# A change to a kernel

A Trainium2 kernel in raw Bass. Each change is traced through the code before it is run; then its result is given, and at the end why.

## The inputs

The reference program's inputs, by name, type and shape:

~~~text
L0_attn_x: float32 [16, 256, 128]
L0_attn_phazor_init_re: float32 [128]
L0_attn_phazor_init_im: float32 [128]
L0_attn_phazor_angle: float32 [128]
L0_attn_ln_minus_ln_phazor_abs: float32 [128]
L0_attn_last_conv_re: float32 [128]
L0_attn_last_conv_im: float32 [128]
L0_attn_ln_phazor_scale: float32 [128]
L0_ffn_router: float32 [128, 8]
L0_ffn_experts_gate: float32 [8, 128, 64]
L0_ffn_experts_up: float32 [8, 128, 64]
L0_ffn_experts_down: float32 [8, 64, 128]
L0_ffn_shared_gate: float32 [128, 128]
L0_ffn_shared_up: float32 [128, 128]
L0_ffn_shared_down: float32 [128, 128]
L1_attn_gamma: float32 [128]
L1_attn_w_q: float32 [128, 1024]
L1_attn_w_kv: float32 [128, 2048]
L1_attn_null_kv: float32 [16, 4, 64]
L1_attn_q_scale: float32 [64]
L1_attn_k_scale: float32 [64]
L1_attn_w_out: float32 [1024, 128]
L1_ffn_router_w: float32 [128, 4]
L1_ffn_router_b: float32 [4]
L1_ffn_load_balancer: float32 [4]
L1_ffn_sw_w1: float32 [128, 512]
L1_ffn_sw_w3: float32 [128, 512]
L1_ffn_sw_w2: float32 [512, 128]
L1_ffn_me_eq_w: float32 [128, 128]
L1_ffn_me_eq_b: float32 [128]
L1_ffn_me_wv: float32 [128, 128]
L1_ffn_me_bv: float32 [128]
L1_ffn_me_wo: float32 [128, 128]
L1_ffn_me_bo: float32 [128]
L1_ffn_me_c1w: float32 [128, 256]
L1_ffn_me_c1b: float32 [256]
L1_ffn_me_c2w: float32 [256, 128]
L1_ffn_me_c2b: float32 [128]
L1_ffn_ce_syn_w: float32 [128, 128]
L1_ffn_ce_syn_b: float32 [128]
L1_ffn_ce_wv: float32 [128, 128]
L1_ffn_ce_bv: float32 [128]
L1_ffn_ce_wo: float32 [128, 128]
L1_ffn_ce_bo: float32 [128]
L1_ffn_ce_n1g: float32 [128]
L1_ffn_ce_n1b: float32 [128]
L1_ffn_ce_f1w: float32 [128, 256]
L1_ffn_ce_f1b: float32 [256]
L1_ffn_ce_f2w: float32 [256, 128]
L1_ffn_ce_f2b: float32 [128]
L1_ffn_ce_n2g: float32 [128]
L1_ffn_ce_n2b: float32 [128]
L1_ffn_ce_gen_w: float32 [128, 128]
L1_ffn_ce_gen_b: float32 [128]
L1_ffn_ml_w1: float32 [128, 512]
L1_ffn_ml_b1: float32 [512]
L1_ffn_ml_w2: float32 [512, 128]
L1_ffn_ml_b2: float32 [128]
~~~

## The kernel

This version passes the check below. Parts that the changes do not touch are left out, as marked.

~~~python
from contextlib import ExitStack
import numpy as np
from concourse import mybir
F32 = mybir.dt.float32
F32R = mybir.dt.float32r
I32 = mybir.dt.int32
U32 = mybir.dt.uint32
ALU = mybir.AluOpType
ACT = mybir.ActivationFunctionType
AX_X = mybir.AxisListType.X
P = 128
EPS = 1e-5
# ... lines 13 to 119 left out
a_scores.0 f_out.3 a_scores.1 a_mix.0 a_mix.1 a_mix.2 a_scores.2 a_mix.3 a_oT.0 a_scores.3 a_mix.4 a_oT.1 a_mix.5
# ... lines 121 to 124 left out
f_stats.0 f_stats.1 a_ss.0.0 f_apply.0 f_apply.1 a_ss.0.1 a_ss.1.0 a_u.0.0 f_route f_ce a_u.0.1 f_hid.0 f_ce_apply a_ss.1.1 f_hid.1 a_u.1.0
a_u.1.1 a_ss.2.0 f_pick a_ss.2.1 f_hid.2 a_null a_u.2.0 f_ce2 a_ss.3.0 a_u.2.1 a_ss.3.1 f_hid.3 a_u.3.0 a_u.3.1
f_ce2_apply f_out.0 a_nexp f_out.1 f_out.2 a_mix.0 f_out.3 a_mix.1 a_mix.2 a_mix.3 a_mix.4 a_mix.5 a_mix.6 a_mix.7
a_mix.8 a_mix.9 a_mix.10 a_mix.11 a_mix.12 a_mix.13 f_end_stats a_mix.14 a_mix.15 f_end a_o.0 a_o.1 a_end.0 a_end.1
""",
    "ACT": """
a_m.0 a_m.1 f_turn.0 f_turn.1 f_sw.0 f_pick f_me.0 a_t.0 f_sw.1 a_m.2 f_ceT a_v.0 f_sw.2 f_relu.0 f_relu.1 a_t.1 a_m.3 f_sw.3
a_v.1 a_t.2 f_ml.0 f_ml.1 f_ml.2 a_t.3 f_me.1 a_v.2 f_ml.3 f_ce2T a_v.3 a_scores.0 a_nexp a_scores.1 a_scores.2
# ... lines 133 to 136 left out
f_stats.0 f_stats.1 a_ss.0.0 a_ss.0.1 a_ss.1.0 f_ce a_ss.1.1 f_ce_apply a_ss.2.0 a_ss.2.1 a_ss.3.0 a_ss.3.1 f_ce2 f_bias
a_scores.0 a_scores.1 a_scores.2 a_scores.3 a_scores.4 a_scores.5 a_scores.6 a_scores.7 a_keep f_end_stats a_o.0 a_o.1
""",
# ... lines 140 to 157 stand in the diff
    def __init__(self, sem, per):
        self.sem, self.per = sem, per
    def at(self, g, n=None):
        return g * self.per + (self.per if n is None else n)
class Norm:
    def __init__(self, sb, signal, name, more=0, twice=False):
# ... lines 164 to 167 left out
        self.steps = signal(name + "_steps", 13 + more)
        self.rooted = signal(name + "_rooted", 1)
        self.scale, self.add = (1.0 + EPS, EPS * EPS) if twice else (1.0, EPS)
class HalfNorm:
    def __init__(self, sb, signal, name, more=0, twice=False):
        self.six = sb(name + "_six", [P, 4, 6])
        self.mv = sb(name + "_mv", [P, 4, 2])
        self.var = sb(name + "_var", [P, 4])
        self.rstd = sb(name + "_rstd", [P, 4])
        self.steps = [signal(f"{name}_steps{h}", 7 + more) for h in range(2)]
        self.rooted = [signal(f"{name}_rooted{h}", 1) for h in range(2)]
        self.scale, self.add = (1.0 + EPS, EPS * EPS) if twice else (1.0, EPS)
def program(nc, a, out):
    x = a["L0_attn_x"]
    B, L, D = x.shape
    SEQ = 2
    G = B // SEQ
    T = SEQ * L // P
    N = T * P
    H, DH, NULLS = 16, 64, 2
# ... lines 188 to 191 left out
    J1 = I1 // P
    E1 = a["L1_ffn_router_w"].shape[1]
# ... lines 194 to 196 left out
    MID = P // 2 - 1
    STEEP = 2
    LOW = 32
    with ExitStack() as ctx:
        def sb(name, shape, dt=F32):
            return ctx.enter_context(nc.sbuf_tensor(name, shape, dt))
        def sem(name):
            return ctx.enter_context(nc.semaphore(name))
        def signal(name, per):
            return Signal(sem(name), per)
        bank = [ctx.enter_context(nc.psum_tensor(f"bank{i}", [P, 512], F32)) for i in range(8)]
# ... lines 208 to 244 left out
        w_sw1 = sb("w_sw1", [P, I1])
        w_sw3 = sb("w_sw3", [P, I1])
        w_sw2 = sb("w_sw2", [P, J1, P])
        w_me = sb("w_me", [P, 2 * P])
# ... lines 249 to 251 left out
        w_gen = sb("w_gen", [P, P])
        w_ml1 = sb("w_ml1", [P, I1])
        w_ml2 = sb("w_ml2", [P, J1, P])
        b_me = sb("b_me", [P, 2])
        b_f1 = sb("b_f1", [P, 2])
        b_ml = sb("b_ml", [P, J1])
# ... lines 258 to 263 left out
        x1 = sb("x1", [P, T, D])
        x2n = sb("x2n", [P, T, D])
        x2 = sb("x2", [P, T, D])
        x3 = sb("x3", [P, T, D])
        x4 = sb("x4", [P, T, D])
        x4m = sb("x4m", [P, T, D])
        xlT = split_weight("xlT", N)
        xaT = split_weight("xaT", N)
        xmT = sb("xmT", [P, N])
        conv = sb("conv", [P, 4, N])
        tanh1 = sb("tanh1", [P, N])
        tanh0 = sb("tanh0", [P, N])[:]
        ce_rows = sb("ce_rows", [P, T, D])
        ce_T = x4m[:].rearrange("p t d -> p (t d)")
# ... lines 278 to 308 left out
        pick1 = sb("pick1", [P, 2, T, 8])
# ... lines 310 to 317 left out
        hid_sw = [mixed_flat[:, j, :] for j in range(4)]
        hid_me = [mixed_flat[:, 4 + j, :] for j in range(2)]
# ... lines 320 to 326 stand in the diff
                 "nz", "theta", "r", "gate", "gamma", "qs", "ks", "eq_b", "me_bv", "me_bo", "syn_b",
                 "ce_bv", "n1b", "n2b", "n1g", "n2g"]
        col = {n: vec[:, i:i + 1] for i, n in enumerate(vlist)}
# ... lines 330 to 375 left out
        pool_made = sem("pool_made")
# ... lines 377 to 382 left out
        w0_rest = sem("w0_rest")
        w0_made = sem("w0_made")
        alibi_made = sem("alibi_made")
# ... lines 386 to 390 left out
        nk_rooted = sem("nk_rooted")
        raw_made = sem("raw_made")
# ... lines 393 to 398 stand in the diff
        stored = signal("stored", 16)
        n_x = Norm(sb, signal, "n_x")
        n_y = Norm(sb, signal, "n_y", more=1)
        n_l = Norm(sb, signal, "n_l")
        n_d = HalfNorm(sb, signal, "n_d", more=1)
        n_a = HalfNorm(sb, signal, "n_a", twice=True)
        n_o = HalfNorm(sb, signal, "n_o", more=1)
        n_m = HalfNorm(sb, signal, "n_m")
# ... lines 407 to 412 stand in the diff
                for k in range(2 if s[0] == "a_v" else 4)]
        USES = len(ring)
# ... lines 415 to 456 left out
        f_cols = signal("f_cols", 2)
        f_pick = signal("f_pick", 10 + 2 * T)
        f_coefd = signal("f_coefd", 1)
        f_gap = signal("f_gap", 1)
        f_gu = signal("f_gu", J1)
        f_tanh = signal("f_tanh", J1)
        f_hid = signal("f_hid", 2 * J1)
        f_me = signal("f_me", 2)
        f_meg = signal("f_meg", 2)
        f_ml = signal("f_ml", J1)
        f_mlg = signal("f_mlg", J1)
        f_ce = signal("f_ce", 4)
        f_ced = signal("f_ced", 3)
        f_res = signal("f_res", 2)
        f_cec = signal("f_cec", 2)
        f_r = signal("f_r", 2)
# ... lines 473 to 484 stand in the diff
            return slice(2 * h * P, 2 * h * P + 2 * P)
        def rows3(ap):
# ... lines 487 to 489 left out
        POOL_SLOPE = POOL_SEL + 6 + H
        POOL_FILLED = POOL_SLOPE + 8
        ACT_MADE = 17
        block = ctx.enter_context(nc.Block())
        def play(steps, S, **group):
            for name, *rest in S:
                if name.lower() in steps:
                    steps[name.lower()](*([] if name[0] == "s" else [group[name[0]]]), *rest)
        def plan(name, steps):
            play(steps, table(PROLOGUE[name]), e=0, l=0, E=1)
            play(steps, table(FIRST[name]), e=2, l=1, a=0)
            for i in range(1, G - 2):
                play(steps, table(MIDDLE[name]), e=i + 2, l=i + 1, a=i, f=i - 1)
            play(steps, table(LAST_L[name]), l=G - 1, a=G - 2, f=G - 3)
# ... lines 504 to 509 left out
        def first(g):
            return known(g) and g == 0
        xv = x.rearrange("(g s) (b p) d -> g p (s b) d", s=SEQ, p=P)
        ov = out.rearrange("(g s) (b p) d -> g p (s b) d", s=SEQ, p=P)
# ... lines 514 to 553 left out
        def _(sp):
            def load_x(g):
                sp.wait_ge(n_y.steps.sem, n_y.steps.at(g - 1))
                sp.dma_start(xin[:], xv[g]).then_inc(x_loaded.sem, 16)
            def store(g):
                sp.wait_ge(n_f.steps.sem, n_f.steps.at(g))
                sp.dma_start(ov[g], x4[:]).then_inc(stored.sem, 16)
            sp.sem_inc(stored.sem, stored.per)
            sp.sem_inc(x_loaded.sem, x_loaded.per)
            for name, v in (("lnabs", "L0_attn_ln_minus_ln_phazor_abs"), ("scale", "L0_attn_ln_phazor_scale"),
# ... lines 564 to 566 left out
                sp.dma_start(col[name], column(a[v])).then_inc(loaded0, 16)
            for dst, src in loads2:
                sp.dma_start(dst, src, allow_slow_non_contiguous=True).then_inc(loaded2, 16)
            for dst, src in loads3:
                sp.dma_start(dst, src, allow_slow_non_contiguous=True).then_inc(loaded3, 16)
            load_x(1)
            load_x(2)
            for i in range(1, G - 2):
                load_x(i + 2)
# ... lines 576 to 583 stand in the diff
            def made_by(i):
                n[0] += 1
                i.then_inc(pool_made, 1)
# ... lines 587 to 589 left out
            pool.wait_ge(pool_made, n[0])
# ... lines 591 to 593 left out
            def s_sel():
                made_by(pool.memset(sel_f, 0.0))
                for r in range(2):
                    pool.wait_ge(pool_made, n[0])
                    made_by(pool.memset(sel_f[LOW * r:LOW * r + E0, :], 1.0))
                for r in range(2):
                    sel_r = sel_f[LOW * r:LOW * r + E0, :]
                    pool.wait_ge(pool_made, n[0])
                    made_by(pool.affine_select(out=sel_r, in_=sel_r, compare_op=ALU.is_ge, fill=0.0, base=0,
                                               pattern=[[1, HID0]], channel_multiplier=-(HID0 // E0)))
                for r in range(2):
                    sel_r = sel_f[LOW * r:LOW * r + E0, :]
                    pool.wait_ge(pool_made, n[0])
                    made_by(pool.affine_select(out=sel_r, in_=sel_r, compare_op=ALU.is_ge, fill=0.0, base=HID0 // E0 - 1,
                                               pattern=[[-1, HID0]], channel_multiplier=HID0 // E0))
                pool.wait_ge(pool_made, n[0])
# ... lines 610 to 638 left out
            def root(norm):
                def step(g):
                    pool.wait_ge(norm.steps.sem, norm.steps.at(g, 9))
                    pool.tensor_tensor(norm.rstd[:], norm.var[:], minus_half[:, 0:4], ALU.pow).then_inc(norm.rooted.sem, 1)
                return step
            def half_root(norm):
                def step(g, h):
                    pool.wait_ge(norm.steps[h].sem, norm.steps[h].at(g, 5))
                    pool.tensor_tensor(norm.rstd[:, 2 * h:2 * h + 2], norm.var[:, 2 * h:2 * h + 2], minus_half[:, 0:2],
                                       ALU.pow).then_inc(norm.rooted[h].sem, 1)
                return step
# ... lines 650 to 657 left out
            def keep_x2(g):
                for h in range(2):
                    if not first(g):
                        pool.wait_ge(n_o.steps[h].sem, n_o.steps[h].at(g - 1))
                    pool.wait_ge(n_d.steps[h].sem, n_d.steps[h].at(g))
# ... lines 663 to 675 left out
            def ce_residual2(g):
                pool.wait_ge(stored.sem, stored.at(g))
                pool.wait_ge(n_c.steps.sem, n_c.steps.at(g))
                pool.tensor_tensor(ce_res, ce_rows[:], row_g1[:].unsqueeze(1).to_broadcast([P, T, D]), ALU.mult).then_inc(f_res.sem, 1)
                pool.wait_ge(f_res.sem, f_res.at(g, 1))
# ... lines 681 to 690 stand in the diff
                    pool.tensor_tensor(terms[e - 1], row_out[:, e, :].unsqueeze(1).to_broadcast([P, T, D]),
                                       pick1[:, 0, :, e:e + 1].to_broadcast([P, T, D]), ALU.mult).then_inc(f_bias.sem, 1)
                    if e > 1:
                        pool.wait_ge(f_bias.sem, f_bias.at(g, 2 * e - 2))
                        pool.tensor_tensor(mix_bias, mix_bias, terms[e - 1], ALU.add).then_inc(f_bias.sem, 1)
            plan("POOL", {
                "s_sel": s_sel, "s_slopes": s_slopes, "s_fill": s_fill, "s_colb": s_colb, "s_scale": null_norms,
# ... lines 698 to 704 stand in the diff
            n = [0]
            def made_by(i):
                n[0] += 1
# ... lines 708 to 719 left out
            def s_phase():
# ... lines 721 to 724 left out
                act.wait_ge(pool_made, POOL_TIME)
# ... lines 726 to 732 left out
            def s_w0():
# ... lines 734 to 736 left out
                act.activation(w0_down[:], w0_down[:], ACT.Copy, scale=0.5).then_inc(w0_rest, 1)
                act.wait_ge(pool_made, POOL_SEL)
                act.activation(sel[:], sel_f, ACT.Copy).then_inc(w0_rest, 1)
                act.activation(coef0[:], sel_f, ACT.Copy, scale=0.0).then_inc(w0_rest, 1)
            def s_alibi():
                act.wait_ge(pool_made, POOL_SLOPE)
                for dst, hs, i in ((bias_k0[:, 0:STEEP], slice(0, STEEP), 0), (bias_k0b[:], slice(0, STEEP), 1),
                                   (bias_k1[:, 0:STEEP], slice(0, STEEP), 0), (bias_k0[:, STEEP:H], slice(STEEP, H), 2),
                                   (bias_k1[:, STEEP:H], slice(STEEP, H), 3)):
                    act.activation(dst, slope[:, hs], ACT.Copy, scale=zraw[:, i:i + 1]).then_inc(alibi_made, 1)
                for k in range(NULLS):
                    for b in range(2):
                        act.activation(bias_null[:, b::2, 0:STEEP, k], slope[:, 0:STEEP].unsqueeze(1).to_broadcast([P, T // 2, STEEP]), ACT.Copy,
                                       scale=float(k - NULLS - MID - P * b)).then_inc(alibi_made, 1)
                    act.activation(bias_null[:, :, STEEP:H, k], slope[:, STEEP:H].unsqueeze(1).to_broadcast([P, T, H - STEEP]), ACT.Copy,
                                   scale=float(k - NULLS - (P - 1))).then_inc(alibi_made, 1)
            def s_scale():
                act.wait_ge(loaded2, 16 * LOADS2)
                act.activation(w_q_raw, w_q_raw, ACT.Copy, scale=col["gamma"]).then_inc(wq_scaled, 1)
                act.activation(w_kv.hi, w_kv_raw, ACT.Copy, scale=col["gamma"]).then_inc(qkv_rounded, 1)
                act.wait_ge(wq_scaled, 1)
                act.activation(w_q.hi, w_q_raw, ACT.Copy).then_inc(qkv_rounded, 1)
            def s_bias():
                act.wait_ge(loaded3, 16 * LOADS3)
                act.activation(w_sw2[:], w_sw2[:], ACT.Copy, scale=0.5).then_inc(f_scaled, 1)
# ... lines 762 to 770 stand in the diff
                made_by(act.activation(nv_zT, bank[0][:, 32:64], ACT.Copy))
                for i in range(2):
                    made_by(act.activation(wT[4 + i], bank[0][:, 128 * (i + 1):128 * (i + 2)], ACT.Copy))
# ... lines 774 to 785 left out
            def s_fold3():
                act.wait_ge(pe_made, 8)
                made_by(act.activation(w_me[:], bank[2][:, 0:256], ACT.Copy))
# ... lines 789 to 792 left out
            def exps0(g):
                act.wait_ge(l_pick.sem, l_pick.at(g, 2 + 2 * T))
# ... lines 795 to 800 stand in the diff
                if j:
                    act.wait_ge(l_hg.sem, l_hg.at(g, j))
                act.activation(tanh0, bank[4][:], ACT.Tanh, scale=0.5).then_inc(l_tanh.sem, 1)
# ... lines 804 to 806 left out
            def projected(g, t):
                ahead = 4 if t == 1 else 2
                for k in range(4):
# ... lines 810 to 815 stand in the diff
                    if t:
                        act.wait_ge(a_ss.sem, a_ss.at(g, 4 * (t - 1) + 2 * (k // 2) + 1))
                    elif not first(g):
                        act.wait_ge(a_ss.sem, a_ss.at(g - 1, 4 * (T - 1) + 2 * (k // 2) + 1))
                    act.activation(square[:, k, :], unit[:, t % 2, k, :], ACT.Square).then_inc(a_sq.sem, 1)
            def flat(g, t):
                for k in range(4):
# ... lines 823 to 828 left out
                    else:
                        act.activation(dst, src, ACT.Copy, scale=qk_scale[:]).then_inc(a_took.sem, 1)
# ... lines 831 to 839 left out
            def score_exps(g, c):
                for s in range(2):
# ... lines 842 to 845 left out
                    if h < STEEP:
                        act.activation(probs[h % 4][:, :, 0, :], k0[:, :, 0, :], ACT.Exp, bias=bias_k0[:, h:h + 1], scale=8.0)
                        act.activation(probs[h % 4][:, :, 1, :], k0[:, :, 1, :], ACT.Exp, bias=bias_k0b[:, h:h + 1],
                                       scale=8.0).then_inc(a_exp.sem, 1)
                    else:
                        act.activation(probs[h % 4][:, :, 0:2, :], k0, ACT.Exp, bias=bias_k0[:, h:h + 1],
                                       scale=8.0).then_inc(a_exp.sem, 1)
                    act.wait_ge(a_s.sem, a_s.at(g, 2 * c + 2))
                    act.activation(probs[h % 4][:, :, 2, :], k1, ACT.Exp, bias=bias_k1[:, h:h + 1],
                                   scale=8.0).then_inc(a_exp.sem, 1)
# ... lines 856 to 861 left out
            def f_apply(g, h):
                act.wait_ge(f_turned.sem, f_turned.at(g, h + 1))
                act.activation(xmT[:, half(h)], bank[4 + h][:, half(h)], ACT.Copy).then_inc(f_cols.sem, 1)
            def f_route(g):
                act.wait_ge(f_pick.sem, f_pick.at(g, 3 + 2 * T))
# ... lines 867 to 881 stand in the diff
            def f_relu_(g, j):
                act.wait_ge(f_r.sem, f_r.at(g, j + 1))
                act.activation(hid_relu[j], bank[6 + j][:], ACT.Relu, bias=b_f1[:, j:j + 1]).then_inc(f_relu.sem, 1)
            def f_ce2_apply(g):
                act.wait_ge(f_gT.sem, f_gT.at(g))
                act.activation(ce_T, bank[6][:], ACT.Copy).then_inc(f_cec.sem, 1)
            plan("ACT", {
# ... lines 889 to 893 left out
                "f_turn": f_apply, "f_pick": f_route, "f_sw": f_sw, "f_me": f_me_, "f_ml": f_ml_,
                "f_cet": f_ce_apply, "f_relu": f_relu_, "f_ce2t": f_ce2_apply,
            })
        @block.vector
        def _(dve):
# ... lines 899 to 907 left out
            def s_phase():
# ... lines 909 to 913 left out
                dve.wait_ge(pool_made, POOL_TIME)
# ... lines 915 to 928 left out
                link(V.tensor_scalar(col["gate"], col["r"], -1.0, 1.0, ALU.mult, ALU.add))
# ... lines 930 to 934 left out
                link(V.tensor_scalar(conv_a[:], part_a[:, 0:L], col["gate"], None, ALU.mult))
                link(V.tensor_scalar(part_b[:, 0:L], c0, col["init_im"], None, ALU.mult))
                link(V.scalar_tensor_tensor(out=part_b[:, 0:L], in0=s0, scalar=col["init_re"], in1=part_b[:, 0:L], op0=ALU.mult, op1=ALU.add))
                link(V.tensor_scalar(conv_b[:], part_b[:, 0:L], col["gate"], None, ALU.mult))
# ... lines 939 to 944 left out
                link(V.tensor_scalar(conv_c[:], part_a[:, 0:L], col["gate"], None, ALU.mult))
# ... lines 946 to 1023 left out
            def half_stats(norm, g, h, tile):
                s = norm.steps[h]
                for t in tiles(h):
                    V.bn_stats(norm.six[:, t, :], tile(t)).then_inc(s.sem, 1)
                dve.wait_ge(s.sem, s.at(g, 2))
                dve.sem_inc(dve_passed, 1)
                for t in tiles(h):
                    V.bn_aggr(norm.mv[:, t, :], norm.six[:, t, :]).then_inc(s.sem, 1)
                dve.wait_ge(s.sem, s.at(g, 4))
                V.tensor_scalar(norm.var[:, 2 * h:2 * h + 2], norm.mv[:, 2 * h:2 * h + 2, 1], norm.scale, norm.add,
                                ALU.mult, ALU.add).then_inc(s.sem, 1)
            def half_apply(norm, g, h, dst, tile):
                dve.wait_ge(norm.rooted[h].sem, norm.rooted[h].at(g))
                for t in tiles(h):
                    V.tensor_scalar(dst[:, t, :], tile(t), norm.mv[:, t, 0:1], norm.rstd[:, t:t + 1],
                                    ALU.subtract, ALU.mult).then_inc(norm.steps[h].sem, 1)
            def half_residual(norm, g, h, dst, normed, res):
                dve.wait_ge(norm.steps[h].sem, norm.steps[h].at(g, 7))
                ts = slice(2 * h, 2 * h + 2)
                V.tensor_tensor(dst[:, ts, :], normed[:, ts, :], res[:, ts, :], ALU.add).then_inc(norm.steps[h].sem, 1)
# ... lines 1044 to 1198 left out
            def f_stats(g, h):
                dve.wait_ge(n_o.steps[h].sem, n_o.steps[h].at(g))
                half_stats(n_m, g, h, lambda t: x3[:, t, :])
            def f_apply(g, h):
# ... lines 1203 to 1209 left out
            def f_ce_apply(g):
                apply(n_c, g, ce_rows, lambda t: ce_rows[:, t, :])
            def f_ce2(g):
                dve.wait_ge(f_ce.sem, f_ce.at(g))
                dve.wait_ge(f_res.sem, f_res.at(g))
                V.tensor_tensor(ce_rows[:], rows3(bank[6][:]), ce_res, ALU.add).then_inc(f_ced.sem, 1)
                dve.wait_ge(f_ced.sem, f_ced.at(g, 3))
                stats(n_c2, g, lambda t: ce_rows[:, t, :])
            def f_ce2_apply(g):
                apply(n_c2, g, ce_rows, lambda t: ce_rows[:, t, :])
            def f_route(g):
                s = f_pick
                for b in range(2):
                    dve.wait_ge(f_ce.sem, f_ce.at(g, b + 1))
# ... lines 1224 to 1234 left out
            def f_pick_(g):
                s = f_pick
# ... lines 1237 to 1243 left out
                for j in range(2):
                    V.tensor_tensor(pick1[:, j, :, :], expert_no[:], idf1[:, :, j:j + 1].to_broadcast([P, T, 8]), ALU.is_equal).then_inc(s.sem, 1)
                dve.wait_ge(s.sem, s.at(g, k + 5))
                for j in range(2):
                    V.tensor_tensor(pick1[:, j, :, :], pick1[:, j, :, :], wt1[:, :, j:j + 1].to_broadcast([P, T, 8]), ALU.mult).then_inc(s.sem, 1)
                dve.wait_ge(s.sem, s.at(g, k + 7))
                V.tensor_tensor(pick1[:, 0, :, :], pick1[:, 0, :, :], pick1[:, 1, :, :], ALU.add).then_inc(f_coefd.sem, 1)
# ... lines 1251 to 1268 stand in the diff
            def f_end(g):
                apply(n_f, g, x4m, lambda t: x4m[:, t, :])
                dve.wait_ge(stored.sem, stored.at(g))
                add_residual(n_f, g, x4, x4m, x3)
            plan("DVE", {
# ... lines 1274 to 1276 left out
                "l_norm": l_norm, "l_turn3": l_turn3, "l_ct": l_cT, "l_xl": l_xl, "l_route": l_route, "l_pick": l_pick_, "l_coef": l_coef, "l_hg": l_hg_, "l_hu": l_hu_,
                "l_hc": l_hc_, "l_dstats": l_down_, "l_end": l_end, "l_astats": a_stats, "l_aapply": a_apply,
                "a_null": a_null, "a_ss": a_sums, "a_u": a_units,
# ... lines 1280 to 1286 stand in the diff
            mm = nc.tensor.matmul
            def mm3(dst, left, right):
                mm(dst, left.hi, right.hi, start=True, stop=False)
                mm(dst, left.hi, right.lo, start=False, stop=False)
                return mm(dst, left.lo, right.hi, start=False, stop=True)
            def turn(dst, src):
                for t in range(4):
                    last = nc.tensor.transpose(dst[:, t * P:(t + 1) * P], src(t), ident[:])
                return last
            pe.wait_ge(pool_made, POOL_IDENT)
            def s_w0():
                pe.wait_ge(w0_made, 1)
                pe.wait_ge(w0_rest, 3)
            def s_turn():
# ... lines 1301 to 1304 left out
                for i in range(2):
                    last = nc.tensor.transpose(bank[0][:, (i + 1) * P:(i + 2) * P], ce_raw[i], ident[:])
                last.then_inc(pe_made, 1)
# ... lines 1308 to 1311 left out
                for i in range(3):
                    last = nc.tensor.transpose(bank[7][:, i * P:(i + 1) * P], me_raw[i], ident[:])
                last.then_inc(pe_made, 1)
            def s_fold1():
                pe.wait_ge(act_made, 14)
                mm(bank[7][:, 3 * P:], wT[5], ce_raw[2], start=True, stop=True).then_inc(pe_made, 1)
                mm(bank[1][:, 0:2 * P], wT[2], me_c1, start=True, stop=True).then_inc(pe_made, 1)
            def s_fold2():
                pe.wait_ge(act_made, 15)
                mm(bank[1][:, 2 * P:], wT[1], me_p1, start=True, stop=True).then_inc(pe_made, 1)
# ... lines 1322 to 1324 left out
            def s_fold4():
# ... lines 1326 to 1332 left out
                for j in range(2):
                    js = slice(j * P, (j + 1) * P)
# ... lines 1335 to 1341 left out
                for c in range(8):
                    last = mm(bank[7][0:H * NULLS, P:2 * P], nv_pad[:, c, :], w_out[:, c, :], start=(c == 0), stop=(c == 7))
# ... lines 1344 to 1359 left out
            def l_route(g):
                pe.wait_ge(l_low.sem, l_low.at(g, 1))
                for t in range(T):
                    last = mm3(bank[3][:, 8 * t:8 * t + 8], xlT[:, t * P:(t + 1) * P], w0_router)
# ... lines 1364 to 1366 left out
            def l_cT(g):
# ... lines 1368 to 1370 left out
                for t in range(T):
                    last = nc.tensor.transpose(bank[6][0:E0, t * P:(t + 1) * P], pick0[:, 0, t, :], ident[:])
# ... lines 1373 to 1391 left out
            def l_down_(g, t):
# ... lines 1393 to 1395 left out
                for j in range(J0 + 1):
                    last = mm(bank[4 + t // 2][:, t * P:(t + 1) * P], hid0[:, j, t * P:(t + 1) * P], w0_down[:, j, :],
# ... lines 1398 to 1406 left out
            def a_null(g):
# ... lines 1408 to 1412 left out
                for t in range(T):
                    last = mm3(bank[3][:, 32 * t:32 * t + 32], xaT[:, t * P:(t + 1) * P], w_nk)
# ... lines 1415 to 1438 left out
            def a_scores(g, c):
# ... lines 1440 to 1447 left out
                def key1(s, b):
                    rs = slice(64 * s, 64 * s + 64)
                    ts = slice(2 * P * b + P, 2 * P * (b + 1))
# ... lines 1451 to 1464 left out
            def a_mix_(g, h):
# ... lines 1466 to 1477 left out
                for t in range(T):
                    b, k = t // 2, t % 2
                    dst = bank[pv_bank(g, h)][:, t * P:(t + 1) * P]
                    last = mm(dst, pr[:, b, 2 * k, :], wide_val(t, h), start=True, stop=(k == 0))
                    if k:
                        last = mm(dst, pr[:, b, 1, :], wide_val(t - 1, h), start=False, stop=True)
                last.then_inc(a_pv.sem, 1)
            def a_oT_(g, c):
# ... lines 1486 to 1491 left out
                elif c == 0:
                    pe.wait_ge(f_eb.sem, f_eb.at(g - 1))
# ... lines 1494 to 1497 left out
                else:
                    pe.wait_ge(a_pn.sem, a_pn.at(g))
                    for t in range(T):
                        last = nc.tensor.transpose(bank[1][0:H * NULLS, t * P:(t + 1) * P],
                                                   null_p[:, t, :, :].rearrange("p h n -> p (h n)"), ident[:])
                    last.then_inc(a_oT.sem, 1)
            def a_out_(g, h):
                pe.wait_ge(a_oc.sem, a_oc.at(g))
                for t in tiles(h):
                    ts = slice(t * P, (t + 1) * P)
                    for c in range(8):
                        mm(out_bank(h)[:, ts], outT[:, c, ts], w_out[:, c, :], start=(c == 0), stop=False)
                    last = mm(out_bank(h)[:, ts], null_pT[:, ts], w_nv[:], start=False, stop=True)
                last.then_inc(a_out.sem, 1)
            def f_turn(g, h):
                pe.wait_ge(n_m.steps[h].sem, n_m.steps[h].at(g))
                if not (known(g) and g == G - 1):
                    pe.wait_ge(l_low.sem, l_low.at(g + 1, 3 + h))
                half_turn(h, x4m).then_inc(f_turned.sem, 1)
            def f_ce_(g, h):
                pe.wait_ge(f_cols.sem, f_cols.at(g, h + 1))
                for t in tiles(h):
                    last = mm(ce_and_logits(h)[:, t % 2, :], xmT[:, t * P:(t + 1) * P], w_cr[:], start=True, stop=True)
# ... lines 1521 to 1555 stand in the diff
                pe.wait_ge(f_relu.sem, f_relu.at(g))
                for t in range(T):
                    ts = slice(t * P, (t + 1) * P)
                    for j in range(2):
                        last = mm(bank[6][:, ts], hid_relu[j][:, ts], w_f2[:, j, :], start=(j == 0), stop=(j == 1))
                last.then_inc(f_ce.sem, 1)
            def f_ce2_apply(g):
                pe.wait_ge(n_c2.steps.sem, n_c2.steps.at(g))
                turn(bank[6], lambda t: ce_rows[:, t, :]).then_inc(f_gT.sem, 1)
            def f_out(g, t):
                ts = slice(t * P, (t + 1) * P)
# ... lines 1567 to 1582 stand in the diff
                "e_turn1": e_turn1, "l_turn2": l_turn2, "l_turn3": l_turn3, "l_route": l_route, "l_ct": l_cT,
                "l_g": l_g_, "l_u": l_u_, "l_c": l_c_, "l_down": l_down_,
# ... lines 1585 to 1591 stand in the diff
    for name, value in inputs.items():
        v = np.ascontiguousarray(value)
        arrays[f"in_{name}"] = v
# ... lines 1595 to 1605 left out
~~~

## The check

Each version is built for the chip and then run in the instruction-level simulator with its race detector on. The run must end, and the outputs must be finite and agree with the reference within bounds. A version can fail by a data race, a semaphore race, a deadlock, NaN or inf, wrong values, a read of memory that it has not written, or a refusal by the build. The simulator fills memory that was never written with NaN and refuses most reads of bytes that still belong to an earlier tile.

## Change 1, to the kernel above

~~~diff
--- before.py
+++ after.py
@@ -140,18 +140,16 @@
 }
 LAST_F = {
     "PE": """
-f_turn.0 f_turn.1 f_ce.0 f_ce.1 f_sw.0 f_me.0 f_sw.1 f_ceT f_relu.0 f_relu.1 f_sw.2 f_ce2 f_sw.3 f_me.1 f_ml.0 f_ml.1 f_ce2T f_ml.2
-f_ml.3 f_out.0 f_out.1 f_out.2 f_out.3
+f_turn.0 f_turn.1 f_ce.0 f_ce.1 f_sw.0 f_me.0 f_sw.1 f_ceT f_relu.0 f_relu.1 f_sw.2 f_ce2 f_sw.3 f_me.1 f_ml.0 f_ml.1 f_ce2T f_ml.2 f_ml.3 f_out.0 f_out.1 f_out.2 f_out.3 f_gen.0 f_gen.1
 """,
     "DVE": """
-f_stats.0 f_stats.1 f_apply.0 f_apply.1 f_route f_ce f_hid.0 f_ce_apply f_pick f_hid.1 f_hid.2 f_ce2 f_hid.3 f_ce2_apply f_out.0 f_out.1
-f_out.2 f_out.3 f_end_stats f_end
+f_stats.0 f_stats.1 f_apply.0 f_apply.1 f_route f_ce f_hid.0 f_ce_apply f_pick f_hid.1 f_hid.2 f_ce2 f_hid.3 f_ce2_apply f_out.0 f_out.1 f_out.2 f_out.3 f_gen.0 f_zstats.0 f_gen.1 f_zstats.1 f_zend.0 f_zend.1
 """,
     "ACT": """
 f_turn.0 f_turn.1 f_sw.0 f_me.0 f_pick f_sw.1 f_ceT f_relu.0 f_relu.1 f_sw.2 f_sw.3 f_me.1 f_ml.0 f_ml.1 f_ce2T f_ml.2 f_ml.3
 """,
     "POOL": """
-f_stats.0 f_stats.1 f_ce f_ce_apply f_ce2 f_bias f_end_stats
+f_stats.0 f_stats.1 f_ce f_ce_apply f_ce2 f_bias f_zstats.0 f_zstats.1
 """,
 }
 class Signal:
@@ -320,7 +318,6 @@
         hid_relu = [mixed_flat[:, 6 + j, :] for j in range(2)]
         hid_ml = [square[:, j, :] for j in range(4)]
         null_pT = tanh1[0:H * NULLS, :]
-        mix_bias = ce_rows[:]
         ce_res = x4[:]
         outT = qT
         vlist = ["angle", "lnabs", "scale", "init_re", "init_im", "last_re", "last_im", "decay", "z",
@@ -393,6 +390,7 @@
         pad_made = sem("pad_made")
         v2_made = sem("v2_made")
         all_set = sem("all_set")
+        last_stored = sem("last_stored")
         dve_passed = sem("dve_passed")
         pool_passed = sem("pool_passed")
         x_loaded = signal("x_loaded", 16)
@@ -407,6 +405,7 @@
         n_c = Norm(sb, signal, "n_c")
         n_c2 = Norm(sb, signal, "n_c2")
         n_f = Norm(sb, signal, "n_f", more=1)
+        n_z = HalfNorm(sb, signal, "n_z", more=1)
         def table(text):
             return [(n, *map(int, rest)) for n, *rest in (step.split(".") for step in text.split())]
         ring = [(s[0][2], *s[1:], k) for s in table(MIDDLE["PE"]) if s[0] in ("a_m", "a_t", "a_v")
@@ -473,12 +472,33 @@
         f_relu = signal("f_relu", 2)
         f_gT = signal("f_gT", 1)
         f_e = signal("f_e", T)
+        f_gen = signal("f_gen", 2)
         f_bias = signal("f_bias", 5)
         f_eb = signal("f_eb", E1 * T)
         def ce_and_logits(b):
             return bank[6 + b][:, 0:2 * (P + 8)].rearrange("p (t d) -> p t d", t=2)
         def out_bank(h):
             return bank[7 if h else 3]
+        def ending(g):
+            return g == G - 1
+        def sw_banks(g, j):
+            return (bank[0], bank[1]) if ending(g) and j % 2 else (bank[4], bank[5])
+        def me_bank(g, j):
+            return bank[2 + j] if ending(g) else bank[7]
+        def ml_bank(g, j):
+            return bank[2 + j % 2] if ending(g) else bank[4 + j % 2]
+        def mix_bank(g, t):
+            return bank[(4, 5, 0, 1)[t]] if ending(g) else bank[4 + t]
+        def gen_bank(h):
+            return bank[2 + h]
+        def tanh_f(g, j):
+            return conv[:, 0, :] if ending(g) and j % 2 else tanh1[:]
+        def mixed_out(g):
+            return x1 if ending(g) else x4m
+        def mix_terms(g):
+            if ending(g):
+                return [conv[:, k, :].rearrange("p (t d) -> p t d", t=T) for k in (1, 2, 3)]
+            return (ce_rows[:], ce_res, ce_res)
         def tiles(h):
             return range(2 * h, 2 * h + 2)
         def half(h):
@@ -576,8 +596,11 @@
                 store(i - 1)
             store(G - 3)
             store(G - 2)
-            store(G - 1)
-            sp.wait_ge(stored.sem, stored.at(G))
+            for h in range(2):
+                sp.wait_ge(n_z.steps[h].sem, n_z.steps[h].at(0))
+                sp.dma_start(ov[G - 1][:, 2 * h:2 * h + 2, :], x4[:, 2 * h:2 * h + 2, :]).then_inc(last_stored, 16)
+            sp.wait_ge(stored.sem, stored.at(G - 1))
+            sp.wait_ge(last_stored, 32)
         @block.gpsimd
         def _(pool):
             n = [0]
@@ -681,10 +704,12 @@
                 pool.tensor_tensor(ce_res, ce_res, row_res[:].unsqueeze(1).to_broadcast([P, T, D]), ALU.add).then_inc(f_res.sem, 1)
             def weigh_biases(g):
                 pool.wait_ge(f_coefd.sem, f_coefd.at(g))
-                pool.wait_ge(f_gT.sem, f_gT.at(g))
+                if not ending(g):
+                    pool.wait_ge(f_gT.sem, f_gT.at(g))
                 if not (known(g) and g >= G - 2):
                     pool.wait_ge(n_l.steps.sem, n_l.steps.at(g + 2))
-                terms = (ce_rows[:], ce_res, ce_res)
+                terms = mix_terms(g)
+                mix_bias = terms[0]
                 for e in range(1, E1):
                     if e == E1 - 1:
                         pool.wait_ge(f_bias.sem, f_bias.at(g, e))
@@ -698,7 +723,7 @@
                 "e_stats": root(n_x), "e_scan": conv_gains, "l_turn2": root(n_y), "l_res": root(n_l), "l_dstats": half_root(n_d),
                 "l_astats": half_root(n_a), "a_keep": keep_x2, "a_ss": norms, "a_scores": mask, "a_o": half_root(n_o),
                 "f_stats": half_root(n_m), "f_ce": root(n_c), "f_ce_apply": ce_residual2, "f_ce2": root(n_c2),
-                "f_bias": weigh_biases, "f_end_stats": root(n_f),
+                "f_bias": weigh_biases, "f_end_stats": root(n_f), "f_zstats": lambda g, h: half_root(n_z)(0, h),
             })
         @block.scalar
         def _(act):
@@ -762,9 +787,6 @@
                 act.wait_ge(pe_made, 9)
                 act.activation(w_f1[:], w_f1[:], ACT.Copy, scale=col["n1g"]).then_inc(f_scaled, 1)
                 act.activation(w_gen[:], w_gen[:], ACT.Copy, scale=col["n2g"]).then_inc(f_scaled, 1)
-                act.wait_ge(pool_made, POOL_FILLED)
-                act.wait_ge(alibi_made, 11)
-                act.wait_ge(w0_rest, 3)
             def s_turn():
                 act.wait_ge(pe_made, 1)
                 made_by(act.activation(nk_zT, bank[0][:, 0:32], ACT.Copy))
@@ -795,6 +817,8 @@
                 act.activation(exp0[:], exp0[:], ACT.Exp).then_inc(l_exp.sem, 1)
             def coef_cols(g):
                 act.wait_ge(l_routed.sem, l_routed.at(g, 2))
+                if first(g):
+                    act.wait_ge(w0_rest, 3)
                 act.activation(coef0T.hi, bank[6][0:E0, :], ACT.Copy).then_inc(l_cols.sem, 1)
             def tanh_l(g, j):
                 act.wait_ge(l_g.sem, l_g.at(g, j + 1))
@@ -810,6 +834,9 @@
                     if k % ahead == 0:
                         for i in range(k, k + ahead):
                             n = use("m", t, i)
+                            if first(g) and t == 0:
+                                act.wait_ge(pool_made, POOL_FILLED)
+                                act.wait_ge(alibi_made, 11)
                             act.wait_ge(a_put.sem, a_put.at(g, n + 1))
                             act.activation(unit[:, t % 2, i, :], bank[n % 3][:], ACT.Copy).then_inc(a_took.sem, 1)
                     act.wait_ge(a_took.sem, a_took.at(g, use("m", t, k) + 1))
@@ -867,15 +894,15 @@
                 act.activation(gap1[:], gap1[:], ACT.Tanh, scale=0.5).then_inc(f_gap.sem, 1)
             def f_sw(g, j):
                 act.wait_ge(f_gu.sem, f_gu.at(g, j + 1))
-                act.activation(tanh1[:], bank[4][:], ACT.Tanh, scale=0.5).then_inc(f_tanh.sem, 1)
+                act.activation(tanh_f(g, j), sw_banks(g, j)[0][:], ACT.Tanh, scale=0.5).then_inc(f_tanh.sem, 1)
             def f_me_(g, j):
                 act.wait_ge(f_me.sem, f_me.at(g, j + 1))
-                act.activation(hid_me[j], bank[7][:], ACT.Gelu, bias=b_me[:, j:j + 1]).then_inc(f_meg.sem, 1)
+                act.activation(hid_me[j], me_bank(g, j)[:], ACT.Gelu, bias=b_me[:, j:j + 1]).then_inc(f_meg.sem, 1)
             def f_ml_(g, j):
                 act.wait_ge(f_ml.sem, f_ml.at(g, j + 1))
                 if j == 0 and not (known(g) and g == G - 1):
                     act.wait_ge(a_ss.sem, a_ss.at(g + 1))
-                act.activation(hid_ml[j], bank[4 + j % 2][:], ACT.Gelu, bias=b_ml[:, j:j + 1]).then_inc(f_mlg.sem, 1)
+                act.activation(hid_ml[j], ml_bank(g, j)[:], ACT.Gelu, bias=b_ml[:, j:j + 1]).then_inc(f_mlg.sem, 1)
             def f_ce_apply(g):
                 act.wait_ge(f_ce.sem, f_ce.at(g, 3))
                 act.activation(ce_T, bank[6][:], ACT.Copy).then_inc(f_cec.sem, 1)
@@ -1251,18 +1278,33 @@
             def f_sw(g, j):
                 s = f_hid
                 dve.wait_ge(f_tanh.sem, f_tanh.at(g, j + 1))
-                V.scalar_tensor_tensor(out=hid_sw[j], in0=tanh1[:], scalar=1.0, in1=bank[4][:], op0=ALU.add, op1=ALU.mult).then_inc(s.sem, 1)
+                gate, up = sw_banks(g, j)
+                V.scalar_tensor_tensor(out=hid_sw[j], in0=tanh_f(g, j), scalar=1.0, in1=gate[:], op0=ALU.add, op1=ALU.mult).then_inc(s.sem, 1)
                 dve.wait_ge(s.sem, s.at(g, 2 * j + 1))
-                V.tensor_tensor(hid_sw[j], hid_sw[j], bank[5][:], ALU.mult).then_inc(s.sem, 1)
+                V.tensor_tensor(hid_sw[j], hid_sw[j], up[:], ALU.mult).then_inc(s.sem, 1)
             def f_out(g, t):
                 dve.wait_ge(f_e.sem, f_e.at(g, t + 1))
                 if t == 0:
                     dve.wait_ge(f_bias.sem, f_bias.at(g))
-                for e in range(E1):
-                    if e:
-                        dve.wait_ge(f_eb.sem, f_eb.at(g, E1 * t + e))
-                    V.scalar_tensor_tensor(out=x4m[:, t, :], in0=bank[4 + t][:, e * P:(e + 1) * P], scalar=pick1[:, 0, t, e:e + 1],
-                                           in1=x4m[:, t, :] if e else mix_bias[:, t, :], op0=ALU.mult, op1=ALU.add).then_inc(f_eb.sem, 1)
+                acc = mixed_out(g)[:, t, :]
+                for n, e in enumerate((0, 1, 3) if ending(g) else range(E1)):
+                    if n:
+                        dve.wait_ge(f_eb.sem, f_eb.at(g, (3 if ending(g) else E1) * t + n))
+                    V.scalar_tensor_tensor(out=acc, in0=mix_bank(g, t)[:, e * P:(e + 1) * P], scalar=pick1[:, 0, t, e:e + 1],
+                                           in1=acc if n else mix_terms(g)[0][:, t, :], op0=ALU.mult, op1=ALU.add).then_inc(f_eb.sem, 1)
+            def f_gen_(g, h):
+                dve.wait_ge(f_gen.sem, f_gen.at(0, h + 1))
+                dve.wait_ge(f_eb.sem, f_eb.at(g, 3 * T))
+                for t in tiles(h):
+                    V.scalar_tensor_tensor(out=x1[:, t, :], in0=gen_bank(h)[:, t * P:(t + 1) * P], scalar=pick1[:, 0, t, 2:3],
+                                           in1=x1[:, t, :], op0=ALU.mult, op1=ALU.add).then_inc(f_eb.sem, 1)
+            def z_stats(g, h):
+                dve.wait_ge(f_eb.sem, f_eb.at(g, 3 * T + 2 * h + 2))
+                half_stats(n_z, 0, h, lambda t: x1[:, t, :])
+            def z_end(g, h):
+                half_apply(n_z, 0, h, x1, lambda t: x1[:, t, :])
+                dve.wait_ge(stored.sem, stored.at(g))
+                half_residual(n_z, 0, h, x4, x1, x3)
             def f_end_stats(g):
                 dve.wait_ge(f_eb.sem, f_eb.at(g))
                 stats(n_f, g, lambda t: x4m[:, t, :])
@@ -1280,7 +1322,7 @@
                 "a_nexp": a_nexp_, "a_mix": a_mixes, "a_o": a_out_, "a_end": a_end,
                 "f_stats": f_stats, "f_apply": f_apply, "f_route": f_route, "f_pick": f_pick_, "f_ce": f_ce_,
                 "f_ce_apply": f_ce_apply, "f_ce2": f_ce2, "f_ce2_apply": f_ce2_apply, "f_hid": f_sw, "f_out": f_out,
-                "f_end_stats": f_end_stats, "f_end": f_end,
+                "f_end_stats": f_end_stats, "f_end": f_end, "f_gen": f_gen_, "f_zstats": z_stats, "f_zend": z_end,
             })
         @block.tensor
         def _(pe):
@@ -1521,35 +1563,47 @@
                 last.then_inc(f_ce.sem, 1)
             def f_sw(g, j):
                 js = slice(j * P, (j + 1) * P)
-                if j:
+                gate, up = sw_banks(g, j)
+                if j == 0:
+                    pe.wait_ge(f_cols.sem, f_cols.at(g))
+                elif not ending(g):
                     pe.wait_ge(f_hid.sem, f_hid.at(g, 2 * j))
-                else:
-                    pe.wait_ge(f_cols.sem, f_cols.at(g))
-                mm(bank[4][:], w_sw1[:, js], xmT[:], start=True, stop=True)
-                mm(bank[5][:], w_sw3[:, js], xmT[:], start=True, stop=True).then_inc(f_gu.sem, 1)
+                elif j >= 2:
+                    pe.wait_ge(f_hid.sem, f_hid.at(g, 2 * j - 2))
+                mm(gate[:], w_sw1[:, js], xmT[:], start=True, stop=True)
+                mm(up[:], w_sw3[:, js], xmT[:], start=True, stop=True).then_inc(f_gu.sem, 1)
             def f_me_(g, j):
                 js = slice(j * P, (j + 1) * P)
-                if j:
+                if ending(g):
+                    pe.wait_ge(f_cols.sem, f_cols.at(g))
+                elif j:
                     pe.wait_ge(f_meg.sem, f_meg.at(g, 1))
                     pe.wait_ge(f_relu.sem, f_relu.at(g, 2))
                 else:
                     pe.wait_ge(f_pick.sem, f_pick.at(g, 2))
                     pe.wait_ge(f_ced.sem, f_ced.at(g, 2))
-                mm(bank[7][:], w_me[:, js], xmT[:], start=True, stop=True).then_inc(f_me.sem, 1)
+                mm(me_bank(g, j)[:], w_me[:, js], xmT[:], start=True, stop=True).then_inc(f_me.sem, 1)
             def f_ml_(g, j):
                 js = slice(j * P, (j + 1) * P)
-                if j < 2:
+                if ending(g) and j < 2:
+                    pe.wait_ge(f_meg.sem, f_meg.at(g, j + 1))
+                elif j < 2:
                     pe.wait_ge(f_hid.sem, f_hid.at(g))
                 else:
                     pe.wait_ge(f_mlg.sem, f_mlg.at(g, j - 1))
-                mm(bank[4 + j % 2][:], w_ml1[:, js], xmT[:], start=True, stop=True).then_inc(f_ml.sem, 1)
+                mm(ml_bank(g, j)[:], w_ml1[:, js], xmT[:], start=True, stop=True).then_inc(f_ml.sem, 1)
             def f_ce_apply(g):
                 pe.wait_ge(n_c.steps.sem, n_c.steps.at(g))
+                if ending(g):
+                    pe.wait_ge(f_pick.sem, f_pick.at(g, 2))
                 turn(bank[6], lambda t: ce_rows[:, t, :]).then_inc(f_ce.sem, 1)
             def f_relu_(g, j):
                 js = slice(j * P, (j + 1) * P)
                 pe.wait_ge(f_cec.sem, f_cec.at(g, 1))
-                if j:
+                if ending(g) and j:
+                    pe.wait_ge(f_pick.sem, f_pick.at(g, 2))
+                    pe.wait_ge(f_ced.sem, f_ced.at(g, 2))
+                elif j:
                     pe.wait_ge(f_meg.sem, f_meg.at(g, 1))
                 mm(bank[6 + j][:], w_f1[:, js], ce_T, start=True, stop=True).then_inc(f_r.sem, 1)
             def f_ce2(g):
@@ -1567,16 +1621,26 @@
                 if t == 0:
                     pe.wait_ge(f_mlg.sem, f_mlg.at(g))
                     pe.wait_ge(f_meg.sem, f_meg.at(g))
-                    pe.wait_ge(f_cec.sem, f_cec.at(g))
-                out_b = bank[4 + t]
+                    if ending(g):
+                        pe.wait_ge(f_hid.sem, f_hid.at(g))
+                    else:
+                        pe.wait_ge(f_cec.sem, f_cec.at(g))
+                out_b = mix_bank(g, t)
                 for j in range(J1):
                     mm(out_b[:, 0:P], hid_sw[j][:, ts], w_sw2[:, j, :], start=(j == 0), stop=(j == J1 - 1))
                 for j in range(2):
                     mm(out_b[:, P:2 * P], hid_me[j][:, ts], w_c2[:, j, :], start=(j == 0), stop=(j == 1))
-                mm(out_b[:, 2 * P:3 * P], ce_T[:, ts], w_gen[:], start=True, stop=True)
+                if not ending(g):
+                    mm(out_b[:, 2 * P:3 * P], ce_T[:, ts], w_gen[:], start=True, stop=True)
                 for j in range(J1):
-                    last = mm(out_b[:, 3 * P:], hid_ml[j][:, ts], w_ml2[:, j, :], start=(j == 0), stop=(j == J1 - 1))
-                last.then_inc(f_e.sem, 1)
+                    done = mm(out_b[:, 3 * P:], hid_ml[j][:, ts], w_ml2[:, j, :], start=(j == 0), stop=(j == J1 - 1))
+                done.then_inc(f_e.sem, 1)
+            def f_gen_(g, h):
+                pe.wait_ge(f_cec.sem, f_cec.at(g))
+                pe.wait_ge(f_mlg.sem, f_mlg.at(g))
+                for t in tiles(h):
+                    done = mm(gen_bank(h)[:, t * P:(t + 1) * P], ce_T[:, t * P:(t + 1) * P], w_gen[:], start=True, stop=True)
+                done.then_inc(f_gen.sem, 1)
             plan("PE", {
                 "s_w0": s_w0, "s_turn": s_turn, "s_fold1": s_fold1, "s_fold2": s_fold2, "s_fold3": s_fold3, "s_fold4": s_fold4,
                 "s_split": s_split,
@@ -1585,7 +1649,7 @@
                 "l_x": l_x, "a_null": a_null, "a_m": a_m, "a_t": a_t, "a_v": a_v,
                 "a_scores": a_scores, "a_mix": a_mix_, "a_ot": a_oT_, "a_out": a_out_,
                 "f_turn": f_turn, "f_ce": f_ce_, "f_sw": f_sw, "f_me": f_me_, "f_ml": f_ml_,
-                "f_cet": f_ce_apply, "f_relu": f_relu_, "f_ce2": f_ce2, "f_ce2t": f_ce2_apply, "f_out": f_out,
+                "f_cet": f_ce_apply, "f_relu": f_relu_, "f_ce2": f_ce2, "f_ce2t": f_ce2_apply, "f_out": f_out, "f_gen": f_gen_,
             })
 def build(nc, inputs):
     arrays, args = {}, {}
~~~

### Trace

1. Hunks in order.
- LAST_F tables: PE gains f_gen.0/1. DVE replaces f_end_stats and f_end with f_gen, f_zstats, f_zend; POOL replaces f_end_stats with f_zstats.
- Names: global `mix_bias` is dropped; semaphore `last_stored`, HalfNorm `n_z` and signal `f_gen` are added.
- Helpers for g == G-1: sw banks (4,5)/(0,1), me banks 2,3, ml banks 2,3, mix banks 4,5,0,1, gen banks 2,3, tanh in `conv[:, 0]`, terms in `conv[:, 1..3]`, accumulator x1.
- SP: last store split in two, final waits changed.
- POOL: `weigh_biases` skips f_gT when ending; root for n_z.
- ACT: three waits leave `s_bias`; w0_rest goes to `coef_cols`, POOL_FILLED and alibi_made to `projected`; bank choices.
- DVE: f_sw, f_out with three experts, f_gen_, z_stats, z_end.
- PE: f_sw, f_me, f_ml, f_ceT, f_relu, f_out, f_gen_.

2. Last group, sw. With j=0, PE waits `f_cols.at(g)`, so ACT has read the turned halves out of banks 4 and 5. With j=1 there is no further wait, and it writes banks 0,1. Could an attention reader still be on them? `f_cols` follows f_turned, n_m, n_o and a_out, and `a_out_` waits `a_oc.at(g)`, which follows the copies of the transposed output. At j=2, `f_hid.at(g, 2)` means both DVE reads of j=0 are finished; at j=3, `f_hid.at(g, 4)` covers j=1. Banks are safe.

3. Tanh buffers. ACT j=2 rewrites tanh1 after `f_gu.at(g, 3)`, whose matmul came after f_hid 2, so DVE's read of tanh1 for j=0 is over. j=3 rewrites conv[:,0] after f_hid 4. The shape is [P, N] with N=512, the same as tanh1. Each is written by ACT before DVE reads it through `f_tanh.at(g, j + 1)`.

4. me and ml. me.0 goes to bank 2 and me.1 to bank 3 after f_cols. Bank 3 was out_bank(0); its DVE reads feed n_o half 0, which `f_stats` waits on before n_m, and PE waits n_m. ml.0 reuses bank 2 after `f_meg.at(g, 1)`, ml.1 bank 3 after 2. ml.2 waits f_mlg 1, ml.3 waits 2. Each ACT reader is awaited.

5. Banks 6 and 7. me.0 used to wait f_pick 2 and f_ced 2, and no longer does. Does ceT or relu overwrite logits? ceT writes bank 6 and now waits `f_pick.at(g, 2)` plus n_c, whose statistics follow the f_ced reads. relu.0 writes bank 6 after f_cec 1. relu.1 writes bank 7 after the same f_pick 2 and f_ced 2. The dropped waits are carried over.
The old me.1 wait on f_relu 2 guarded bank 7; me.1 now uses bank 3, so nothing is lost there.

6. f_out on PE, t=0: waits f_mlg, f_meg, and all of f_hid. Banks 4,5,0,1 were last read by DVE in f_hid steps, the last being count 8. The hid buffers are complete by the same waits. Columns 2P:3P are not written; DVE takes e in (0, 1, 3) and never reads them. Each column group is closed before the next opens, so a `start` that clears the bank's bits harms no open sum, as the Trainium skill's PSUM page describes it.

7. f_gen on PE: `f_cec.at(g)` = second copy, so ce_T is final. f_mlg full frees banks 2 and 3. ce_T lies in x4m; does the accumulator overwrite it before gen reads? `mixed_out` gives x1 when ending, so x4m is untouched.

8. f_eb counts. t=0 raises to 1,2,3 with waits at 1,2; t=1 starts 4, waits 3+1=4 and 5; t=3 waits 10, 11 and ends at 12. f_gen waits 12, h=0 raises to 14, z_stats.0 waits 12+2=14; h=1 raises to 16, z_stats.1 waits 16. One engine makes all increments. The outside wait `f_eb.at(g - 1)` reaches only G-2, a full group of 16. `f_gen.at(0, h + 1)` waits 1 and 2, and PE increments once per half.

9. Bias terms. E1=4: products and sums give 1, 3, 5 increments, matching `f_bias` per 5. In the ending case terms[0..2] are conv 1,2,3, first written by POOL; terms[0] is read by DVE after `f_bias.at(g)`. Dropping f_gT was for ce_rows, which PE transposes; ce_rows is no longer written here. Is conv still in use? Its users belong to the scan and l stages of G-1; f_coefd(G-1) is behind the whole attention of that group, which depends on those results. The conv readers themselves are in left-out lines, but the data chain runs through them.
x1 is likewise an l-stage tile; DVE writes it after that chain.

10. n_z. half_stats gives 2+2+1=5, the POOL root waits 5, apply makes 7, residual waits 7 and makes 8, per = 7+1. SP waits `at(0)` = 8. rooted per 1, waited at 1. x1 is normalised in place after rooted, so the bn_stats reads are finished. Scale and EPS equal n_f's. The POOL op has legal SBUF operands.

11. x4. `z_end` waits `stored.at(G-1)` = 16G: the initial 16 plus G-1 stores. That is attainable, and store(G-2) has finished reading x4. ce_res in x4 was last read by f_ce2, awaited through f_ced 3. Half-0 DMA and half-1 writes are disjoint. Final waits are 16G and 32, both exact. No printed wait needs n_f at G-1.

12. Deadlock in LAST_F. PE f_ceT needs DVE f_ce_apply, which follows f_hid.0, needing ACT f_sw.0, issued early. DVE f_pick needs ACT f_pick, which precedes f_sw.1. PE f_sw.3 needs f_hid.1, after f_pick. PE f_ce2T needs DVE after f_hid.3, which needs PE f_sw.3, earlier. ACT takes f_ce2T before ml.2; PE issues them in that order. POOL f_bias precedes f_zstats and DVE f_out precedes f_zstats too. No cycle.

13. Moved ACT waits. alibi_made 11 = 5 + 2*3 is about ACT's bias writes; those to bias_k0, bias_k0b and bias_k1 are read in score_exps, which comes after `projected(0, 0)`. w0_rest 3 covers coef0 before `coef0T.hi` is written; `if first(g)` catches group 0 of the prologue. POOL_FILLED now comes before the first unit copy. Would some ACT step between s_bias and a_m.0 touch a filled buffer? The prologue order and the eight fills are left out; the printed ACT steps exps0, tanh_l and coef_cols show no such operand.

14. Growth is 96+32+16+16 = 160 bytes per partition and six semaphores, small. Removed `mix_bias` has no printed remaining use outside the local name in `weigh_biases`. `ov[G - 1][:, 2 * h:2 * h + 2, :]` slices the merged (s b) dim, matching x4's half.

15. No fault is found. The riskiest new access is PE writing banks 0 and 1 at f_sw.1 without its own wait; it is closed by `pe.wait_ge(f_cols.sem, f_cols.at(g))` at j=0 and the chain from a_oc. The residual risk is the relocated setup waits, with hidden neighbours. The forecast is a pass.

Verdict before the run: it passes the check (chance of passing: 82 in 100).

### Result

The version passed the check. It also gave the right result on a Trainium2 chip.

## Why change 1 passed

A near version deadlocked:

~~~text
DeadlockException: Deadlock detected!
simulate(): machine quiescent with 7 timeline(s) still parked — deadlock:
  Core 0: DVE is stuck at I-8034 (EventSemaphore, just before kernel.py:1297): f_gen (Sem222) is 2 and must be >= 15. Everything found on this core that adds to it has run; PE I-13947 (Matmult, kernel.py:1640) is the last in program order.
  Core 0: ACT is stuck at I-13954 (EventSemaphore, just after kernel.py:903): barrier_Pool_Activation_PE_DVE_SP_release (Sem97) is 0 and must be >= 1. PL I-13963 (EventSemaphore) would add 4, but comes 5 instructions after I-1145, where PL is stuck.
[cut]
~~~

From that version to this one:

~~~diff
--- before.py
+++ after.py
@@ -788,7 +788,4 @@
                 act.activation(w_f1[:], w_f1[:], ACT.Copy, scale=col["n1g"]).then_inc(f_scaled, 1)
                 act.activation(w_gen[:], w_gen[:], ACT.Copy, scale=col["n2g"]).then_inc(f_scaled, 1)
-                act.wait_ge(pool_made, POOL_FILLED)
-                act.wait_ge(alibi_made, 11)
-                act.wait_ge(w0_rest, 3)
             def s_turn():
                 act.wait_ge(pe_made, 1)
@@ -821,4 +818,6 @@
             def coef_cols(g):
                 act.wait_ge(l_routed.sem, l_routed.at(g, 2))
+                if first(g):
+                    act.wait_ge(w0_rest, 3)
                 act.activation(coef0T.hi, bank[6][0:E0, :], ACT.Copy).then_inc(l_cols.sem, 1)
             def tanh_l(g, j):
@@ -836,4 +835,7 @@
                         for i in range(k, k + ahead):
                             n = use("m", t, i)
+                            if first(g) and t == 0:
+                                act.wait_ge(pool_made, POOL_FILLED)
+                                act.wait_ge(alibi_made, 11)
                             act.wait_ge(a_put.sem, a_put.at(g, n + 1))
                             act.activation(unit[:, t % 2, i, :], bank[n % 3][:], ACT.Copy).then_inc(a_took.sem, 1)
@@ -1292,5 +1294,5 @@
                                            in1=acc if n else mix_terms(g)[0][:, t, :], op0=ALU.mult, op1=ALU.add).then_inc(f_eb.sem, 1)
             def f_gen_(g, h):
-                dve.wait_ge(f_gen.sem, f_gen.at(g, h + 1))
+                dve.wait_ge(f_gen.sem, f_gen.at(0, h + 1))
                 dve.wait_ge(f_eb.sem, f_eb.at(g, 3 * T))
                 for t in tiles(h):
~~~

The easiest place to break is the count on `f_gen`. The signal has two increments per group (`signal("f_gen", 2)`), but only `LAST_F` holds `f_gen.0 f_gen.1`. PE therefore raises it exactly twice in the whole run, while every caller passes g = G-1.

By `at`, which returns `g * self.per + n`, a wait indexed by the real group asks for 2(G-1) + 1 at h = 0. The near version wrote `f_gen.at(g, h + 1)`, and its message reads "f_gen (Sem222) is 2 and must be >= 15". So G-1 = 7, and both PE increments had already run. ACT's stuck barrier waits for PL, whose own line is cut; by the code, POOL's last steps wait for `n_z` counts that DVE raises only after its `f_gen` wait, so this is likely downstream.

The present line, `f_gen.at(0, h + 1)`, asks for 1 and then 2. The repair also moves three ACT waits, but none of them is on `f_gen` or changes how often it is raised. The same indexing from zero holds for `n_z`: `half_root(n_z)(0, h)`, `half_stats(n_z, 0, h, ...)` and SP's `n_z.steps[h].at(0)`, which is 8 against 2 + 2 + 1 + 2 + 1 increments.

Waits on signals raised in every group, such as `f_eb` and `f_hid`, rightly keep g. For `f_eb`, 3 * T = 12 expert steps and 4 gen steps make up the group's 16.

The deciding rule comes from the code (`at`, `per` and the step table); the message confirms it.

The trace in hindsight. The forecast was right. Step 8 decided it: "`f_gen.at(0, h + 1)` waits 1 and 2, and PE increments once per half" is the exact line the near version lacked, and step 10 did the same count for `n_z`. Recounted: `f_eb` ends at 12 and then 16, `f_bias` at 5, `n_z` at 8, `alibi_made` at 11, six semaphores and 160 bytes. Step 15 ranked banks 0 and 1 as riskiest rather than this index. Steps 2, 5, 9, 12 and 13 leaned partly on left-out lines (a_oc copies, f_ced reads, conv readers, the f_pick gap, prologue order); the pass settles those in the simulator, and the chip run gave the right result.

To carry over. When a signal or norm is raised only in one special last group, compare each wait's group index with how many increments the step table really issues, and index from 0 on every engine that waits.
